# A change to a kernel

A Trainium2 kernel in Tile. Each change is traced through the code before it is run; then its result is given, and at the end why.

## The inputs

The reference program's inputs, by name, type and shape:

~~~text
x: float32 [4, 256, 128]
ctx_1024: float32 [4, 512, 128]
mask_BxS2_bk0: bool [4, 512]
mask_BxS2_bf1: bool [4, 512]
mask_1x1xSxS2_if1: int32 [1, 1, 256, 512]
L0_attn_W_qkv: float32 [128, 384]
L0_attn_b_qkv: float32 [384]
L0_attn_W_proj: float32 [128, 128]
L0_attn_b_proj: float32 [128]
L0_xattn_q_w: float32 [128, 128]
L0_xattn_q_b: float32 [128]
L0_xattn_kv_w: float32 [128, 256]
L0_xattn_kv_b: float32 [256]
L0_xattn_proj_w: float32 [128, 128]
L0_xattn_proj_b: float32 [128]
L0_ffn_gate_w: float32 [128, 32]
L0_ffn_shared_gate_w: float32 [128, 256]
L0_ffn_shared_up_w: float32 [128, 256]
L0_ffn_shared_down_w: float32 [256, 128]
L0_ffn_routed_gate_w: float32 [32, 128, 256]
L0_ffn_routed_up_w: float32 [32, 128, 256]
L0_ffn_routed_down_w: float32 [32, 256, 128]
L1_attn_Wqkv: float32 [384, 128]
L1_attn_Wout: float32 [128, 128]
L1_xattn_Wq: float32 [128, 128]
L1_xattn_bq: float32 [128]
L1_xattn_Wk: float32 [128, 128]
L1_xattn_bk: float32 [128]
L1_xattn_Wv: float32 [128, 128]
L1_xattn_bv: float32 [128]
L1_xattn_Wo: float32 [128, 128]
L1_xattn_bo: float32 [128]
L1_ffn_gate_w: float32 [8, 128]
L1_ffn_w1: float32 [8, 512, 128]
L1_ffn_w2: float32 [8, 128, 512]
L1_ffn_w3: float32 [8, 512, 128]
L2_attn_Wq: float32 [128, 128]
L2_attn_bq: float32 [128]
L2_attn_Wk: float32 [128, 128]
L2_attn_bk: float32 [128]
L2_attn_Wv: float32 [128, 128]
L2_attn_bv: float32 [128]
L2_attn_Wo: float32 [128, 128]
L2_attn_bo: float32 [128]
L2_xattn_gm: float32 [128]
L2_xattn_bm: float32 [128]
L2_xattn_gl: float32 [128]
L2_xattn_bl: float32 [128]
L2_xattn_Wq: float32 [128, 1024]
L2_xattn_Wk: float32 [128, 1024]
L2_xattn_Wv: float32 [128, 1024]
L2_xattn_Wo: float32 [1024, 128]
L2_ffn_gate_w: float32 [8, 128]
L2_ffn_w1: float32 [8, 128, 512]
L2_ffn_b1: float32 [8, 512]
L2_ffn_w2: float32 [8, 512, 128]
L2_ffn_b2: float32 [8, 128]
L3_attn_mask: bool [1, 1, 256, 256]
L3_attn_Wq_down: float32 [32, 128]
L3_attn_Wkv_down: float32 [32, 128]
L3_attn_Wq_up: float32 [128, 32]
L3_attn_Wk_up: float32 [128, 32]
L3_attn_Wv_up: float32 [128, 32]
L3_attn_Wout: float32 [128, 128]
L3_xattn_Wq: float32 [128, 128]
L3_xattn_bq: float32 [128]
L3_xattn_Wk: float32 [128, 128]
L3_xattn_bk: float32 [128]
L3_xattn_Wv: float32 [128, 128]
L3_xattn_bv: float32 [128]
L3_xattn_Wo: float32 [128, 128]
L3_xattn_bo: float32 [128]
L3_ffn_w1: float32 [512, 128]
L3_ffn_w2: float32 [128, 512]
~~~

## The kernel

This version passes the check below. Parts that the changes do not touch are left out, as marked.

~~~python
from contextlib import ExitStack, contextmanager
import numpy as np
import concourse.bass as bass
import concourse.tile as tile
from concourse import mybir
from concourse._compat import with_exitstack
F32 = mybir.dt.float32
BF16 = mybir.dt.bfloat16
U8 = mybir.dt.uint8
I32 = mybir.dt.int32
U32 = mybir.dt.uint32
AF = mybir.ActivationFunctionType
ALU = mybir.AluOpType
AX = mybir.AxisListType
PSUM = bass.MemoryType.PSUM
P = 128
B, S, D, H = 4, 256, 128, 16
NT = B * S // P
SK = 512
NKT = SK // P
HD = 8
SCALE8 = HD ** -0.5
# ... lines 23 to 29 stand in the diff
    p[..., :HD] = w.reshape(w.shape[0], 4, 4, HD)
    return p.reshape(w.shape[0], 512)
def _pad_bias(b):
    p = np.zeros((4, 4, 32), b.dtype)
    p[..., :HD] = b.reshape(4, 4, HD)
    return np.ascontiguousarray(p.reshape(4, P).T)
def _col(b):
    return b[:, None]
def _chunks(w):
    n = w.shape[0] // P
    return w.reshape(n, P, -1).transpose(1, 0, 2).reshape(P, -1)
def _cat(*parts):
    return np.ascontiguousarray(np.concatenate(parts, axis=1))
def _words(m):
    return np.ascontiguousarray(m).view(np.int32)
def _constants():
# ... lines 46 to 57 left out
    after = p[:, None] < p[None, :]
    upto = np.concatenate([after[:, :32], p[:, None] <= p[None, :32]], 1)
    parts = (ident, tril, m72, m4, iota, trig, gm, gs, p[:, None], after, upto)
    return _cat(*[a.astype(np.float32) for a in parts])
# ... lines 62 to 65 left out
def _layout(i):
# ... lines 67 to 69 left out
    a["ctx"] = f["ctx_1024"].reshape(B * SK, D)
    m = f["mask_BxS2_bk0"]
    a["mbk0"] = _words(m.reshape(1, B * SK))
    a["mbk0T"] = _words(m.reshape(B, NKT, P).transpose(2, 0, 1).reshape(P, B * NKT))
    m = f["mask_BxS2_bf1"]
    a["mbf1"] = _words(m.reshape(1, B * SK))
    a["mbf1T"] = _words(m.reshape(B, NKT, P).transpose(2, 0, 1).reshape(P, B * NKT))
    a["mif1"] = f["mask_1x1xSxS2_if1"].reshape(S, SK)
# ... lines 78 to 111 left out
    a["w3f"] = _cat(f["L3_ffn_w1"].T, _chunks(f["L3_ffn_w2"].T))
    a["rows"] = np.concatenate([
# ... lines 114 to 138 left out
def decoder(ctx: ExitStack, tc: tile.TileContext, dr, out):
    nc = tc.nc
    V, A, G, T = nc.vector, nc.scalar, nc.gpsimd, nc.tensor
    const = ctx.enter_context(tc.tile_pool(name="const", bufs=1))
    small = ctx.enter_context(tc.tile_pool(name="small", bufs=4))
# ... lines 144 to 146 left out
    psum = [None]
    def ps(tag):
        cols = 1024 if tag == "sc" else 512
        return psum[0].tile([P, cols], F32, tag=tag, name=tag, bufs=BANKS.get(tag, 2))
    @contextmanager
    def psum_pool(name):
        with tc.tile_pool(name=name, bufs=2, space=PSUM) as psum[0]:
            yield
    def load(name, dtype=F32, shape=None, src=None, pool=None, on=None):
        src = dr[name] if src is None else src
        shape = list(src.shape) if shape is None else shape
# ... lines 158 to 169 left out
    rows = load("rows", shape=[P, 12 * P], src=dr["rows"].to_broadcast([P, 12 * P]))
    cn = const.tile([P, B * NKT, D], F32, tag="cn", name="cn")
    nc.sync.dma_start(cn, dr["ctx"].rearrange("(t p) d -> p t d", p=P))
# ... lines 173 to 176 left out
    def row(n, m=1):
        return rows[:, n * P : (n + m) * P]
# ... lines 179 to 185 left out
    after = const.tile([P, P], BF16, tag="after", name="after")
# ... lines 187 to 192 left out
    G.memset(upto[:, P:], 10.0)
    V.tensor_copy(upto[:, :P], cst[:, _C_TRIL:_C_M72])
    onesb = const.tile([P, P], BF16, tag="onesb", name="onesb")
    G.memset(onesb, 1.0)
    iotab = const.tile([P, P], BF16, tag="iotab", name="iotab")
    V.tensor_copy(iotab, iota)
    V.tensor_copy(after, cst[:, _C_AFTER:_C_UPTO])
    V.tensor_copy(upto_bf, cst[:32, _C_UPTO:_C_END])
    slots = const.tile([32, 8], F32, tag="slots", name="slots")
    V.tensor_scalar(slots, iota[:32, :8], float(P), None, ALU.mult)
    halves = const.tile([P, 2], F32, tag="halves", name="halves")
    G.memset(halves, -0.5)
# ... lines 205 to 211 left out
    def normalise(srcs, dsts, on=None):
        n = len(srcs)
        mv = small.tile([P, 2, 2], F32, tag="mv", name="mv")
        for i, s in enumerate(srcs):
            st = small.tile([P, 6], F32, tag="st", name="st")
            V.bn_stats(st, s)
            V.bn_aggr(mv[:, i, :], st)
        ve = small.tile([P, 2], F32, tag="ve", name="ve")
        G.tensor_scalar(ve[:, :n], mv[:, :n, 1], EPS, None, ALU.add)
        rs = small.tile([P, 2], F32, tag="rs", name="rs")
        G.tensor_tensor(rs[:, :n], ve[:, :n], halves[:, :n], ALU.pow)
        for i, (s, d) in enumerate(zip(srcs, dsts)):
            (on or V).tensor_scalar(
                d, s, mv[:, i, 0:1], rs[:, i : i + 1], ALU.subtract, ALU.mult
            )
    def transposed(srcs, dst, move=evacuate, tag="pt"):
        for c in range(0, len(srcs), 4):
            some = srcs[c : c + 4]
            tp = ps(tag)
            for i, s in enumerate(some):
                T.transpose(tp[:, i * P : (i + 1) * P], s, ident)
            move(dst[:, c * P : (c + len(some)) * P], tp[:, : len(some) * P])
    def normalised_T(b, pool, dst=None, keep=None, tag="pt", on=None):
        if dst is None:
            dst = pool.tile([P, S], F32, tag="xnT", name="xnT", bufs=3)
        xn = []
        for i in range(2):
            n = keep[2 * b + i] if keep else pool.tile([P, D], F32, tag="xn", name="xn", bufs=4)
            xn.append(n)
        normalise([x[2 * b], x[2 * b + 1]], xn, on)
        transposed(xn, dst, tag=tag)
        return dst
    cT = const.tile([P, B * SK], F32, tag="cT", name="cT")
    def padded_queries(pool, ps_, bias, scale):
        qT = pool.tile([P, 4, S], F32, tag="qT", name="qT")
        pv = ps_.rearrange("p (g s) -> p g s", g=4)
        for g in range(4):
            V.tensor_scalar(qT[:, g, :], pv[:, g, :], bias[:, g : g + 1], scale, ALU.add, ALU.mult)
        return qT
    def project(w, rhs, n=4):
        acc = ps("sc")
        for g in range(n):
            T.matmul(
                acc[:, g * S : (g + 1) * S], lhsT=w[:, g * P : (g + 1) * P], rhs=rhs,
# ... lines 256 to 263 stand in the diff
        oT = pool.tile([P, P], F32, tag="oT", name="oT")
        transposed([o], oT)
        y = ps("ms")
        T.matmul(y[:, :P], lhsT=oT, rhs=wo, start=True, stop=True)
        V.tensor_tensor(x[t], x[t], y[:, :P], ALU.add)
    def divided(pool, po, n, d):
        pv = po[:, : n * (d + 1)].rearrange("p (h e) -> p h e", h=n)
        rd = small.tile([P, H], F32, tag="rd", name="rd")
        V.reciprocal(rd[:, :n], pv[:, :, d])
        o = pool.tile([P, n * d], F32, tag="o", name="o")
        V.tensor_tensor(
            o.rearrange("p (h d) -> p h d", h=n), pv[:, :, :d],
            rd[:, :n].unsqueeze(2).to_broadcast([P, n, d]), ALU.mult,
        )
        return o
    def probs_T(pool, p, n):
        blocks = []
        for c in range(0, n, 4):
            m = min(4, n - c)
            tp = ps("pt")
            for i in range(m):
                T.transpose(tp[:, i * P : (i + 1) * P], p[:, (c + i) * P : (c + i + 1) * P], ident)
            sb = pool.tile([P, 512], F32, tag="pT", name="pT", bufs=4)
            evacuate(sb[:, : m * P], tp[:, : m * P])
            blocks += [sb[:, i * P : (i + 1) * P] for i in range(m)]
        return blocks
    def add_bias(t, n):
        G.tensor_tensor(x[t], x[t], row(n), ALU.add)
    def attn_pool(st, name):
        return st.enter_context(tc.tile_pool(name=name, bufs=2))
    def key_mask(pool, name, keep):
        rows_ = pool.tile([P, B * SK // 4], I32, tag="mrow", name="mrow", bufs=1)
        nc.sync.dma_start(rows_, dr[name].to_broadcast([P, B * SK // 4]))
        cols = pool.tile([P, B * NKT // 4], I32, tag="mcol", name="mcol", bufs=1)
        nc.sync.dma_start(cols, dr[name + "T"])
        out = []
        for t, dtype in ((rows_, BF16), (cols, F32)):
            t = t.bitcast(U8)
            m = pool.tile(list(t.shape), dtype, tag=f"n{t.shape[1]}", name=f"n{t.shape[1]}", bufs=1)
            if keep:
                V.tensor_scalar(m, t, 0.0, NEG, ALU.is_equal, ALU.mult)
            else:
                V.tensor_scalar(m, t, NEG, None, ALU.mult)
            out.append(m)
        return out
    def spread(fns, start, end):
        n = len(fns)
        return [(start + (end - start) * (i + 0.5) / n, f) for i, f in enumerate(fns)]
    def call(f, *args):
        return lambda *more: f(*args, *more)
    class Unit:
        def __init__(u, b, nk, weights, prelude, context, q_bias=None, k_bias=None, v_bias=None,
                     rows_mask=None, row_mask=None, cols_mask=None, key_bias=None, clip=False):
            u.b, u.nk, u.weights, u.prelude, u.context = b, nk, weights, prelude, context
# ... lines 318 to 324 stand in the diff
            t = pool.tile([P, n_keys // P, H, 32], F32, tag=f"v{i}", name=f"v{i}", bufs=1)
            V.memset(t, 0.0)
            V.memset(t[:, :, :, HD : HD + 1], 1.0)
            vbuf.append(t)
            t = pool.tile([P, 2, 4, 32], BF16, tag=f"mp{i}", name=f"mp{i}", bufs=1)
            V.memset(t, 0.0)
            mbuf.append(t)
# ... lines 332 to 338 stand in the diff
            else:
                A.activation(q, acc, AF.Identity, bias=u.q_bias, scale=SCALE8)
            u.qm = pool.tile([P, 4, S], F32, tag="qm", name="qm", bufs=3)
# ... lines 342 to 348 stand in the diff
            else:
# ... lines 350 to 356 stand in the diff
                    start=True, stop=True,
                )
            src = vp[:, : u.nk].rearrange("p (t h d) -> p t h d", t=u.nkt, h=H)
            dst = u.v[:, : u.nkt, :, :HD]
            if u.v_bias is None:
                V.tensor_copy(dst, src)
            else:
                bias = u.v_bias.rearrange("p (h d) -> p h d", h=H)
# ... lines 365 to 370 stand in the diff
                sc = ps("s1").rearrange("p (h k) -> p h k", h=per)
                def mask(j=j, sc=sc):
                    T.matmul(
                        sc[:, 0, :], lhsT=onesb[32 * j : 32 * j + 1, :],
                        rhs=u.row_mask[32 * j : 32 * j + 1, :], start=True, stop=False,
                    )
                def score(i, r=r, sc=sc):
                    T.matmul(
                        sc[:, i, :], lhsT=u.qm[r, g + i, qt * P : (qt + 1) * P], rhs=u.kc[r, :],
                        start=u.row_mask is None, stop=True,
                    )
                def read(j=j, sc=sc):
                    if u.rows_mask is None:
                        V.tensor_reduce(u.mx[:, qt, j, g : g + per], sc, AX.X, ALU.max)
                        return
                    for i in range(per):
                        junk = pool.tile([P, SK], BF16, tag="junk", name="junk")
                        V.tensor_tensor_reduce(
                            junk[:, : u.nk], sc[:, i, :], u.rows_mask(qt), 1.0, -3e38, ALU.add,
                            ALU.max, accum_out=u.mx[:, qt, j, g + i : g + i + 1],
                        )
                steps = [call(score, i) for i in range(per)]
                if u.row_mask is not None:
                    steps = [mask] + steps
                head.append(steps[0])
                tail += steps[1:]
                reads.append(read)
            return [], head, tail, reads
        def parts(u):
            mp = mbuf[u.n % 2]
            V.tensor_copy(mp[:, :, :, 0:4], u.mx)
            r1 = small.tile([P, 2, 4, 4], F32, tag="r1", name="r1")
# ... lines 403 to 409 stand in the diff
                )
            u.mT = pool.tile([P, S], BF16, tag="mT", name="mT")
            evacuate(u.mT, tp[:, :S])
        def columns_of(u, gp, kt, half):
            first = kt * P if u.clip else 0
            masks, heads, reads = [], [[], [], []], []
            for j, r in row_tiles(half):
                sc = ps("s1").rearrange("p (g q) -> p g q", g=2)[:, :, first:]
# ... lines 418 to 422 left out
                def less(i, j=j, sc=sc):
                    r = slice(32 * j, 32 * j + 12)
                    T.matmul(
                        sc[:, i, :], lhsT=selg[r, gp + i, :], rhs=u.mT[r, :],
                        start=u.cols_mask is None and i == 0, stop=False,
                    )
                def score(r=r, sc=sc):
                    T.matmul(
                        sc, lhsT=u.kc[r, kt * P : (kt + 1) * P], rhs=u.qm[r, gp : gp + 2, first:],
                        start=u.clip, stop=True,
                    )
                def read(j=j, sc=sc):
                    p = u.pr[gp, kt, j] = pool.tile([P, 2, S], F32, tag="pr", name="pr", bufs=12)
                    dst = p[:, :, first:]
                    if u.clip:
                        cl = pool.tile([P, 2, S], F32, tag="cl", name="cl", bufs=4)[:, :, first:]
                        V.scalar_tensor_tensor(
                            cl, sc, -10.0,
                            upto[:, : S - first].unsqueeze(1).to_broadcast([P, 2, S - first]),
# ... lines 442 to 444 left out
                    elif u.key_bias is None:
# ... lines 446 to 448 left out
                if u.cols_mask is not None:
                    masks.append(mask)
                if not u.clip:
                    heads[0].append(call(less, 0))
                    heads[1].append(call(less, 1))
                heads[2].append(score)
                reads.append(read)
            return masks, heads[0] + heads[1] + heads[2], [], reads
        def weighted(u, gp, kt, i):
            if kt + i == 0:
                u.po[gp] = ps("o1").rearrange("p (g q) -> p g q", g=2)
            first = kt * P if u.clip else 0
            for j in range(4):
                T.matmul(
                    u.po[gp][32 * j : 32 * j + 32, i, first:], lhsT=u.v[:, kt, 4 * j + gp + i, :],
                    rhs=u.pr[gp, kt, j][:, i, first:], start=kt + i == 0, stop=kt + i == u.nkt,
                )
            if kt + i == u.nkt:
                u.os = pool.tile([P, 2, S], F32, tag="os", name="os")
                A.copy(u.os, u.po[gp])
# ... lines 469 to 475 stand in the diff
                    T.transpose(tp[:, n * P : (n + 1) * P], u.os[:, i, qt * P : (qt + 1) * P], ident)
            tv = tp.rearrange("p (t g j d) -> p t g j d", t=2, g=2, j=4)
            rd = small.tile([P, 2, 2, 4], F32, tag="rd4", name="rd4")
            V.reciprocal(rd, tv[:, :, :, :, HD])
            for qt in range(2):
                V.tensor_tensor(
                    u.on[:, qt, :, gp : gp + 2, :].rearrange("p j g d -> p g j d"),
                    tv[:, qt, :, :, :HD],
                    rd[:, qt].unsqueeze(3).to_broadcast([P, 2, 4, HD]), ALU.mult,
                )
# ... lines 486 to 495 stand in the diff
                    rhs=u.weights[3], start=True, stop=True,
                )
            V.tensor_tensor(
                xs[:, 2 * u.b : 2 * u.b + 2, :], xs[:, 2 * u.b : 2 * u.b + 2, :],
                y[:, :S].rearrange("p (t d) -> p t d", t=2), ALU.add,
            )
        def prelude(u):
            return [call(f, u) for f in u.prelude] + [call(queries, u), call(keys, u)]
# ... lines 504 to 510 stand in the diff
        def beat(*steps):
            made = [f(half) for f, half in steps]
            for k in range(3):
                for m in made:
                    for f in m[k]:
                        f()
# ... lines 517 to 550 stand in the diff
                at = (i + 1) / len(columns) + 1.01 * step
                late += [(at, call(weighted, u, gp, kt, 0)), (at + step, call(weighted, u, gp, kt, 1))]
                if kt == u.nkt - 1:
# ... lines 554 to 573 stand in the diff
            own, late, step = back(n)
            run(own + front(n) + carried + [i for i in late if i[0] < 1.0])
            following = 1.0
            if n + 1 < len(units):
                following = units[n].nkt / units[n + 1].nkt
            carried = [((at - 1.0) * following, f) for at, f in late if at >= 1.0]
        run(carried)
    def scaled(pool, bias):
        t = pool.tile([P, 1], F32, tag="qb", name="qb", bufs=2)
        V.tensor_scalar(t, bias, SCALE8, None, ALU.mult)
        return t
    def self_units(pool, w, biased, clip, first_row):
# ... lines 586 to 592 stand in the diff
        return [
            Unit(
                b, S, [w[:, i * P : (i + 1) * P] for i in range(4)], [source],
                lambda u, i: u.source[:, i * P : (i + 1) * P], clip=clip,
                **dict(q_bias=q_bias, k_bias=w[:, 513:514], v_bias=row(first_row)) if biased else {},
            )
            for b in range(B)
        ]
# ... lines 601 to 607 stand in the diff
            u.key_source = cT[:, u.b * SK : (u.b + 1) * SK]
            context(u.b)
        return [
            Unit(
                b, SK, [w[:, i * P : (i + 1) * P] for i in range(4)], [source, key_source],
                lambda u, i: u.key_source[:, i * P : (i + 1) * P],
                q_bias=q_bias, k_bias=w[:, 513:514], v_bias=row(first_row),
                **{k: m(b) for k, m in masks.items()},
            )
            for b in range(B)
        ]
    def low_rank_units(pool, w, **masks):
# ... lines 620 to 627 stand in the diff
            u.source, u.key_source = u.latent[0:32, :], u.latent[32:64, :]
        weights = [up[0:32, 0:128], up[32:64, 0:128], up[32:64, 128:256], w[:, 64:192]]
        return [
            Unit(
                b, S, weights, [source], lambda u, i: u.latent[32:64, i * P : (i + 1) * P], **masks
            )
            for b in range(B)
        ]
    def all_normalised_T(pool, keep=None, tag="pt"):
        xnT = pool.tile([P, NT * P], F32, tag="xnT", name="xnT", bufs=1)
        for b in range(B):
            normalised_T(b, pool, dst=xnT[:, b * S : (b + 1) * S], keep=keep, tag=tag)
        return xnT
    def logits_of(pool, xnT, w, n, tag="ms"):
        lp = ps(tag)
        for t in range(NT):
            T.matmul(
                lp[:, t * n : (t + 1) * n], lhsT=xnT[:, t * P : (t + 1) * P], rhs=w,
# ... lines 646 to 648 left out
        A.copy(lg, lp[:, : NT * n].rearrange("p (t e) -> p t e", t=NT))
        return lg
    def top(pool, lg, k):
        mx = pool.tile([P, NT, 8], F32, tag="mx", name="mx", bufs=1)
        ix = pool.tile([P, NT, 8], U32, tag="ix", name="ix", bufs=1)
        n = lg.shape[2]
        for t in range(NT):
            V.max(mx[:, t, :], lg[:, t, :])
            V.max_index(ix[:, t, :], mx[:, t, :], lg[:, t, :])
# ... lines 658 to 660 left out
        for i in range(k):
# ... lines 662 to 666 left out
            hot.append(oh)
        return mx, hot
    def blocks_of(pool, hots, size, widths):
        n_e = hots[0].shape[2]
        n = len(hots) * NT
        hb = pool.tile([P, n, n_e], BF16, tag="hb", name="hb", bufs=1)
        for i, h in enumerate(hots):
            V.tensor_copy(hb[:, i * NT : (i + 1) * NT, :], h)
        sums = small.tile([P, 32], F32, tag="hsum", name="hsum")[:, :n_e]
        V.tensor_reduce(sums, hb.rearrange("p t e -> p e t"), AX.X, ALU.add)
        sumsb = small.tile([P, 32], BF16, tag="hsumb", name="hsumb")[:, :n_e]
        V.tensor_copy(sumsb, sums)
        count = ps("t")[:n_e, :1]
        T.matmul(count, lhsT=sumsb, rhs=onesb[:, :1], start=True, stop=True)
        rank = ps("g")[:, : n * n_e]
        T.matmul(rank, lhsT=after, rhs=hb.rearrange("p t e -> p (t e)"), start=True, stop=False)
# ... lines 683 to 688 left out
        cs = small.tile([32, 1], F32, tag="cs", name="cs")[:n_e]
        V.tensor_copy(cs, count)
        nb = small.tile([32, 8], F32, tag="nb", name="nb")[:n_e]
        V.tensor_scalar(nb, slots[:n_e], cs, None, ALU.is_lt)
        V.tensor_reduce(cs, nb, AX.X, ALU.add)
        nbb = small.tile([32, P], BF16, tag="nbb", name="nbb")[:n_e]
        V.tensor_scalar(nbb, onesb[:n_e], cs, None, ALU.mult)
        cum = ps("t")[:, :64]
        T.matmul(cum, lhsT=nbb, rhs=upto_bf[:n_e], start=True, stop=True)
        base = small.tile([P, 32], F32, tag="base", name="base")[:, :n_e]
        V.tensor_scalar(base, cum[:, :n_e], float(P), None, ALU.mult)
        to = pool.tile([P, n, n_e], F32, tag="to", name="to", bufs=1)
        V.tensor_tensor(
            to, rank.rearrange("p (t e) -> p t e", t=n),
            base.unsqueeze(1).to_broadcast([P, n, n_e]), ALU.add,
        )
        V.tensor_tensor(to, to, hb, ALU.mult)
        slot = small.tile([P, 16], F32, tag="slot", name="slot")[:, :n]
        V.tensor_reduce(slot, to, AX.X, ALU.add)
        index = small.tile([P, 16], I32, tag="index", name="index", bufs=1)[:, :n]
        V.tensor_copy(index, slot)
        split = small.tile([P, 2, 16], I32, tag="split", name="split")[:, :, :n]
# ... lines 711 to 756 left out
    def mixture(pool, n_e, hots, weights, rows_, wh, wd, activate, biases=None):
# ... lines 758 to 765 left out
        groups = [range(b, min(b + 4, size)) for b in range(0, size, 4)]
# ... lines 767 to 779 left out
        def rows_T(b):
            tp = ps("t")[:, :P]
# ... lines 782 to 799 left out
        def turned(b):
            tp = ps("t")
# ... lines 802 to 862 left out
        unsettled.extend(call(settle, b) for b in range(B))
# ... lines 864 to 876 left out
    def ffn0(wh):
        with ExitStack() as st:
# ... lines 879 to 881 left out
            xnT = all_normalised_T(pool, keep=[xn[:, t, :] for t in range(NT)], tag="t")
# ... lines 883 to 916 left out
    def ffn1(wh, wd):
        with ExitStack() as st:
            pool = expert_pools(st, "ffn1")
            xn = pool.tile([P, NT, D], F32, tag="xna", name="xna", bufs=1)
            xnT = all_normalised_T(pool, keep=[xn[:, t, :] for t in range(NT)], tag="t")
            mx, hots = top(pool, logits_of(pool, xnT, gates[:, 32:40], 8, tag="t"), 2)
# ... lines 923 to 934 left out
    def ffn2():
        with ExitStack() as st:
# ... lines 937 to 949 left out
            xnT = all_normalised_T(pool, keep=[xn[:, t, :] for t in range(NT)], tag="t")
# ... lines 951 to 954 left out
            pr = pool.tile([P, NT, 8], F32, tag="pr", name="pr", bufs=1)
# ... lines 956 to 960 left out
            mx, hots = top(pool, pr, 2)
# ... lines 962 to 975 left out
    def strided_attention():
        w = w1x
        nj = SK // 16
        with ExitStack() as st:
# ... lines 980 to 983 left out
            kp = ps("ms")
# ... lines 985 to 999 left out
            vp = ps("ms")
# ... lines 1001 to 1023 left out
            for b in range(B):
                xnT = normalised_T(b, pool)
                qT = padded_queries(pool, project(w[:, 0:512], xnT), w[:, 1280:1284], SCALE8)
                for qt in range(2):
# ... lines 1028 to 1044 left out
                    po = ps("ms")
# ... lines 1046 to 1051 left out
    def linear_attention():
        w = w2a
        with ExitStack() as st:
            pool = attn_pool(st, "l2a")
            aT = pool.tile([P, S, B], F32, tag="aT", name="aT", bufs=1)
            for b in range(B):
                settle()
                xnT = normalised_T(b, pool)
                feats, vals = [], []
                for i in range(2):
                    pp = ps("ms")
                    T.matmul(
                        pp[:, :384], lhsT=xnT[:, i * P : (i + 1) * P], rhs=w[:, 0:384],
# ... lines 1065 to 1067 left out
                    V.tensor_tensor(
                        qk.rearrange("p h d -> p (h d)"), pp[:, :256], row(6, 2), ALU.add
                    )
                    v = pool.tile([P, H, HD + 1], F32, tag="v", name="v", bufs=4)
                    G.memset(v[:, :, HD : HD + 1], 1.0)
                    V.tensor_tensor(
                        v[:, :, :HD], pp[:, 256:384].rearrange("p (h d) -> p h d", h=H),
                        row(8).rearrange("p (h d) -> p h d", h=H), ALU.add,
                    )
                    m = small.tile([P, 32], F32, tag="m32", name="m32")
                    V.tensor_reduce(m, qk, AX.X, ALU.max)
                    V.tensor_tensor(
                        qk, qk, m.unsqueeze(2).to_broadcast([P, 32, HD]), ALU.subtract
                    )
                    A.activation(qk, qk, AF.Exp)
                    r = small.tile([P, 32], F32, tag="r32", name="r32")
                    V.tensor_reduce(r, qk, AX.X, ALU.add)
                    V.reciprocal(r, r)
                    V.tensor_tensor(qk, qk, r.unsqueeze(2).to_broadcast([P, 32, HD]), ALU.mult)
                    cq = pool.tile([P, 32, HD], F32, tag="cq", name="cq")
                    V.tensor_scalar(cq, qk, -1.0, 1.0, ALU.mult, ALU.add)
                    f = pool.tile([P, 2, 2, H, 2, HD], F32, tag="f", name="f", bufs=4)
                    for br, src in enumerate((qk, cq)):
                        for s in range(2):
                            for z in range(2):
# ... lines 1093 to 1095 left out
                                if z == 0:
                                    G.tensor_scalar(dst, part, c, None, ALU.mult)
                                else:
                                    V.tensor_scalar(dst, part, c, None, ALU.mult)
                    feats.append(f.rearrange("p z b h s d -> p z b (h s d)"))
                    vals.append(v)
                kvp = ps("ms")
# ... lines 1103 to 1113 left out
                V.tensor_tensor(
                    kv, kvp[:, :288].rearrange("p (n c) -> p n c", n=4),
                    m72.unsqueeze(1).to_broadcast([P, 4, 72]), ALU.mult,
                )
                for i in range(2):
# ... lines 1119 to 1121 left out
                    po = ps("ms")
                    for n in range(4):
                        T.matmul(
                            po[:, n * 72 : (n + 1) * 72], lhsT=fT[:, n * P : (n + 1) * P],
                            rhs=kv[:, n, :], start=True, stop=True,
                        )
                    pv = po[:, :288].rearrange("p (h e) -> p h e", h=32)
                    z = small.tile([P, 32], F32, tag="z32", name="z32")
                    V.tensor_scalar(z, pv[:, :, HD], 1e-6, None, ALU.max)
                    V.reciprocal(z, z)
                    o2 = pool.tile([P, 2, P], F32, tag="o2", name="o2")
                    V.tensor_tensor(
                        o2.rearrange("p b (h d) -> p (b h) d", h=H), pv[:, :, :HD],
                        z.unsqueeze(2).to_broadcast([P, 32, HD]), ALU.mult,
                    )
                    o = pool.tile([P, P], F32, tag="o", name="o")
                    V.tensor_tensor(o, o2[:, 0, :], o2[:, 1, :], ALU.add)
# ... lines 1139 to 1144 stand in the diff
                y = ps("ms")
                T.matmul(
                    y[:, :P], lhsT=flat[:, t * P : (t + 1) * P], rhs=w[:, 384:512],
                    start=True, stop=True,
                )
                V.tensor_tensor(x[t], x[t], y[:, :P], ALU.add)
    def latent_attention():
        w = w2x
        hd = 64
        nk = SK + S
        nkt = nk // P
        gm, bm, gl, bl = (w[:, 4096 + i : 4097 + i] for i in range(4))
        units = [(b, f) for b in range(B) for f in range(2)]
        hrow = [slice(0, hd), slice(hd, P)]
        with ExitStack() as st:
# ... lines 1160 to 1163 left out
            G.memset(nought, 0.0)
            lbuf = []
            for i in range(2):
                t = pool.tile([P, 2, 2, hd], BF16, tag=f"lp{i}", name=f"lp{i}", bufs=1)
                G.memset(t, 0.0)
                lbuf.append(t)
            kvT, kT, qT, v, lT, oT = {}, {}, {}, {}, {}, {}
            def gained(gain, bias):
                return lambda d, s: V.tensor_scalar(d, s, gain, bias, ALU.mult, ALU.add)
            def norms(b):
                kvT[b] = pool.tile([P, nk], F32, tag="kvT", name="kvT")
                cl = [pool.tile([P, D], F32, tag="xn", name="xn", bufs=6) for _ in range(4)]
                for i in range(0, 4, 2):
                    normalise([cn[:, 4 * b + i, :], cn[:, 4 * b + i + 1, :]], cl[i : i + 2])
                transposed(cl, kvT[b][:, :SK], gained(gm, bm), tag="f")
# ... lines 1179 to 1181 left out
                transposed(xl, kvT[b][:, SK:], gained(gl, bl), tag="f")
            def keys_and_queries(u, c):
                b, f = units[u]
                wc = slice((4 * f + c) * P, (4 * f + c + 1) * P)
                wq, wk = w[:, 0:1024][:, wc], w[:, 1024:2048][:, wc]
# ... lines 1187 to 1189 left out
                T.matmul(kp, lhsT=wk, rhs=kvT[b][:, :SK], start=True, stop=True)
                evacuate(k[:, :SK], kp)
                kp = ps("f")
                T.matmul(kp[:, :S], lhsT=wk, rhs=kvT[b][:, SK:], start=True, stop=True)
                T.matmul(kp[:, S:], lhsT=wq, rhs=kvT[b][:, SK:], start=True, stop=True)
                evacuate(k[:, SK:], kp[:, :S])
                A.activation(q, kp[:, S:], AF.Copy, scale=SCALE64)
            def values_of(u, kt):
# ... lines 1198 to 1200 left out
                vp = ps("f")
                T.matmul(
                    vp, lhsT=kvT[b][:, kt * P : (kt + 1) * P],
                    rhs=w[:, 2048 + 512 * f : 2048 + 512 * (f + 1)], start=True, stop=True,
                )
                evacuate(v[u][:, kt, :], vp)
            tops = {}
            def rows_of(u, c, step):
                b, f = units[u]
                if c == 0 and step == 0:
# ... lines 1211 to 1213 left out
                if step == 0:
                    tops["mx"] = small.tile([P, 2, 2, 2], F32, tag="mxl", name="mxl")
# ... lines 1216 to 1219 left out
                mx, ss = tops["mx"], tops["sc"]
                ntop, total = tops[u]
                sc = [ps("f") for _ in range(2)]
                if step == 0:
# ... lines 1224 to 1254 left out
            def parts(u):
                ntop, total = tops[u]
                ls = small.tile([P, 2, 2, 4], F32, tag="mx", name="mx")
                A.activation(ls, total, AF.Ln)
                V.tensor_tensor(ls, ls, ntop, ALU.subtract)
                mp = lbuf[u % 2]
# ... lines 1261 to 1265 left out
                tp = psum[0].tile([P, 1024], BF16, tag="f", name="f", bufs=3)
# ... lines 1267 to 1272 left out
            pr, po = {}, {}
            def probabilities(u, g, kt):
# ... lines 1275 to 1289 left out
                for h in range(2):
                    p = pr[u, g, kt, h] = pool.tile([P, 2, S], F32, tag="pr", name="pr", bufs=6)
                    if kt < NKT:
                        A.activation(
                            p, sc[h], AF.Exp, bias=neg1T[:, NKT * b + kt : NKT * b + kt + 1]
# ... lines 1295 to 1297 left out
            def weighted(u, g, kt):
                b, f = units[u]
                if kt == 0:
                    po[u, g] = ps("o").rearrange("p (c q) -> p c q", c=2)
                for i in range(2):
                    for h in range(2):
                        n = 2 * (2 * g + i) + h
                        T.matmul(
                            po[u, g][hrow[h], i, :], lhsT=v[u][:, kt, n * hd : (n + 1) * hd],
                            rhs=pr[u, g, kt, h][:, i, :], start=kt + i == 0, stop=kt + i == nkt,
                        )
                if kt == nkt - 1:
                    if g == 0:
                        oT[u] = pool.tile([P, 4, S], F32, tag="oT", name="oT", bufs=3)
                    V.tensor_copy(oT[u][:, 2 * g : 2 * g + 2, :], po[u, g])
            def project_out(u, qt):
                b, _ = units[u]
                y = ps("f")
                for c in range(8):
                    T.matmul(
                        y[:, :P], lhsT=oT[u - 1 + c // 4][:, c % 4, qt * P : (qt + 1) * P],
                        rhs=w[:, 3072 + c * P : 3072 + (c + 1) * P], start=c == 0, stop=c == 7,
                    )
                V.tensor_tensor(x[2 * b + qt], x[2 * b + qt], y[:, :P], ALU.add)
# ... lines 1322 to 1326 left out
            def front(u):
                out = []
                if u + 1 < len(units):
                    out += spread(all_of(rows_of, u + 1, range(4), range(3)), 0.0, 0.75)
                    out += [(0.76, lambda: parts(u + 1))]
                    out += spread(all_of(values_of, u + 1, range(nkt)), 0.1, 0.95)
                if u + 2 < len(units):
                    if u % 2 == 0:
                        out += [(0.05, lambda: norms(units[u + 2][0]))]
                    out += spread(all_of(keys_and_queries, u + 2, range(4)), 0.2, 1.0)
                return out
            def back(u):
                turns = [(g, kt) for g in range(2) for kt in range(nkt)]
                fns = []
                for i, (g, kt) in enumerate(turns):
                    fns.append(lambda g=g, kt=kt: probabilities(u, g, kt))
                    late = (u, *turns[i - 1]) if i else (u - 1, 1, nkt - 1)
                    if late[0] >= 0:
                        fns.append(lambda a=late: weighted(*a))
                    if i in (1, 2) and u and units[u - 1][1] == 1:
                        fns.append(lambda qt=i - 1: project_out(u - 1, qt))
                return spread(fns, 0.0, 1.0)
            def run(items):
                for _, f in sorted(items, key=lambda i: i[0]):
# ... lines 1351 to 1353 left out
                keys_and_queries(0, c)
            first = spread(all_of(rows_of, 0, range(4), range(3)), 0.0, 0.9)
            first += spread(all_of(values_of, 0, range(nkt)), 0.0, 1.0)
            first += spread(all_of(keys_and_queries, 1, range(4)), 0.0, 1.0)
            run(first + [(0.9, lambda: parts(0))])
            for u in range(len(units)):
                run(back(u) + front(u))
            u = len(units) - 1
# ... lines 1362 to 1394 stand in the diff
                V.tensor_scalar(am, am, EPS, None, ALU.max)
                sc = small.tile([P, 1], F32, tag="qs", name="qs")
                V.reciprocal(sc, am)
                V.tensor_scalar(sc, sc, 127.0, None, ALU.mult)
                un = small.tile([P, 1], F32, tag="un", name="un")
                V.reciprocal(un, sc)
                V.tensor_tensor(un, un, ws[:, m : m + 1], ALU.mult)
                q = pool.tile([P, n * P], F32, tag=f"q{n}", name=f"q{n}")
                V.tensor_scalar(q, src, sc, MAGIC, ALU.mult, ALU.add)
                V.tensor_scalar(q, q, MAGIC + 127.0, MAGIC - 128.0, ALU.min, ALU.max)
                qT = pool.tile([P, n * P], BF16, tag=f"qT{n}", name=f"qT{n}")
                transposed(
                    [q[:, i * P : (i + 1) * P] for i in range(n)], qT,
                    lambda d, s: V.tensor_scalar(d, s, MAGIC, None, ALU.subtract),
                )
                return qT, un
            for t in range(NT):
# ... lines 1412 to 1415 left out
                T.matmul(hp, lhsT=qT, rhs=wq[0], start=True, stop=True)
                h = pool.tile([P, 512], F32, tag="h", name="h")
                A.activation(h, hp, AF.Gelu, scale=un)
                qT, un = quantise(h, 4, 1)
                y = ps("ms")
                for ic in range(4):
                    T.matmul(
                        y[:, :P], lhsT=qT[:, ic * P : (ic + 1) * P],
                        rhs=wq[1][:, ic * P : (ic + 1) * P], start=ic == 0, stop=ic == 3,
                    )
# ... lines 1426 to 1432 stand in the diff
        mi = pool.tile([P, n, k], I32, tag="mi", name="mi", bufs=1)
        nc.sync.dma_start(mi, dr[name].rearrange("(t p) k -> p t k", p=P))
        src = mi.bitcast(U8) if words else mi
        m = pool.tile(list(src.shape), BF16, tag=f"n{name}", name=f"n{name}", bufs=1)
        V.tensor_scalar(m, src, 0.0, NEG, ALU.is_equal, ALU.mult)
        return m
    def layer_0(wh):
        with ExitStack() as st:
# ... lines 1441 to 1447 left out
            units += cross_units(
                pool, w0x, 2, context_T,
                row_mask=lambda b: neg0[:, b * SK : (b + 1) * SK],
                key_bias=lambda b: lambda kt: neg0T[:, NKT * b + kt : NKT * b + kt + 1],
            )
            woven(pool, units, SK)
    def layer_1(loads):
        with ExitStack() as st:
# ... lines 1456 to 1458 left out
            units[2].prelude.append(loads)
            woven(pool, units, S)
    def layer_3():
        with ExitStack() as st:
# ... lines 1463 to 1465 left out
            mf, mfT = added_mask(pool, "mif1", 2, False), added_mask(pool, "mif1T", NKT, False)
# ... lines 1467 to 1473 left out
            woven(pool, units, SK)
# ... lines 1475 to 1482 left out
    late = ctx.enter_context(tc.tile_pool(name="late", bufs=1))
    w = {}
    with tc.tile_pool(name="e1", bufs=1) as experts:
        def loads(u):
            for k in ("w1x", "e1h", "e1d", "w2a", "w2x", "w3a", "w3x", "w3f"):
                w[k] = load(k, pool=experts if k[0] == "e" else late, on=A)
        layer_1(loads)
        w1x, w2a, w2x, w3a, w3x, w3f = (w[k] for k in ("w1x", "w2a", "w2x", "w3a", "w3x", "w3f"))
# ... lines 1491 to 1499 left out
def kernel(**inputs):
# ... lines 1501 to 1504 left out
    dr = {
        k: nc.dram_tensor(f"in_{k}", a.shape, mybir.dt.from_np(a.dtype), kind="ExternalInput").ap()
# ... lines 1507 to 1513 left out
~~~

## The check

Each version is built for the chip and then run in the instruction-level simulator with its race detector on. The run must end, and the outputs must be finite and agree with the reference within bounds. A version can fail by a data race, a semaphore race, a deadlock, NaN or inf, wrong values, a read of memory that it has not written, or a refusal by the build. The simulator fills memory that was never written with NaN and refuses most reads of bytes that still belong to an earlier tile. Tile gives a tile its slot at its first write; tiles of one tag take their slots in the order in which the code first writes them, while other ready work may be reordered; a deadlock over slots is found when the kernel is built.

## Change 1, to the kernel above

~~~diff
--- before.py
+++ after.py
@@ -23,7 +23,7 @@
 SCALE64 = 64 ** -0.5
 EPS = 1e-5
 NEG = -1e30
-BANKS = {"s1": 5, "o1": 1, "f": 3, "s": 4, "o": 1, "g": 4}
+BANKS = {"s1": 7, "o1": 1, "f": 3, "s": 4, "o": 1, "g": 4}
 MAGIC = 12582912.0
 def _pad_heads(w):
     p = np.zeros((w.shape[0], 4, 4, 32), w.dtype)
@@ -256,8 +256,8 @@
                 start=True, stop=True,
             )
         return acc
-    def product(lhsT, rhs):
-        acc = ps("ms")[:, : rhs.shape[1]]
+    def product(lhsT, rhs, tag):
+        acc = ps(tag)[:, : rhs.shape[1]]
         T.matmul(acc, lhsT=lhsT, rhs=rhs, start=True, stop=True)
         return acc
     def finish(pool, t, o, wo):
@@ -318,7 +318,7 @@
             u.q_bias, u.k_bias, u.v_bias = q_bias, k_bias, v_bias
             u.rows_mask, u.row_mask, u.cols_mask = rows_mask, row_mask, cols_mask
             u.key_bias, u.clip, u.nkt = key_bias, clip, nk // P
-            u.pr, u.po = {}, {}
+            u.mx, u.pr, u.po = None, {}, {}
     def woven(pool, units, n_keys):
         vbuf, mbuf = [], []
         for i in range(2):
@@ -332,7 +332,7 @@
         def row_tiles(half):
             return [(j, slice(32 * j, 32 * j + 32)) for j in (2 * half, 2 * half + 1)]
         def queries(u):
-            acc = product(u.weights[0], u.source)
+            acc = product(u.weights[0], u.source, "s1")
             q = pool.tile([P, S], F32, tag="q", name="q")
             if u.q_bias is None:
                 A.activation(q, acc, AF.Copy, scale=SCALE8)
@@ -342,7 +342,7 @@
             for g in range(4):
                 G.tensor_scalar(u.qm[:, g, :], q, gmask[:, g : g + 1], None, ALU.mult)
         def keys(u):
-            acc = product(u.weights[1], u.key_source)
+            acc = product(u.weights[1], u.key_source, "s1")
             u.kc = pool.tile([P, u.nk], F32, tag="kc", name="kc", bufs=3)
             if u.k_bias is None:
                 A.copy(u.kc, acc)
@@ -350,7 +350,7 @@
                 A.activation(u.kc, acc, AF.Identity, bias=u.k_bias)
         def values(u):
             u.v = vbuf[u.n % 2]
-            vp = ps("ms")
+            vp = ps("s1")
             for i in range(u.nkt):
                 T.matmul(
                     vp[:, i * P : (i + 1) * P], lhsT=u.context(u, i), rhs=u.weights[2],
@@ -365,6 +365,8 @@
                 for i in range(u.nkt):
                     V.tensor_tensor(dst[:, i], src[:, i], bias, ALU.add)
         def rows_of(u, qt, g, half):
+            if u.mx is None:
+                u.mx = small.tile([P, 2, 4, 4], F32, tag="mx", name="mx")
             per = 512 // u.nk
             head, tail, reads = [], [], []
             for j, r in row_tiles(half):
@@ -403,7 +405,9 @@
             V.tensor_tensor(r1, u.mx, mp[:, :, :, 0:4], ALU.subtract)
             V.tensor_copy(mp[:, :, :, 4:8], r1)
             V.tensor_tensor(mp[:, :, :, 8:12], r1, mp[:, :, :, 4:8], ALU.subtract)
-            tp = psum[0].tile([P, 1024], BF16, tag="ms", name="ms")
+        def parts_T(u):
+            mp = mbuf[u.n % 2]
+            tp = psum[0].tile([P, 1024], BF16, tag="s1", name="s1", bufs=BANKS["s1"])
             for qt in range(2):
                 T.transpose(
                     tp[:, qt * P : (qt + 1) * P], mp[:, qt].rearrange("p j c -> p (j c)"), identb
@@ -469,7 +473,7 @@
         def divided_by_sums(u, gp):
             if gp == 0:
                 u.on = pool.tile([P, 2, 4, 4, HD], F32, tag="on", name="on")
-            tp = ps("ms")
+            tp = ps("s1")
             for qt in range(2):
                 for i in range(2):
                     n = 2 * qt + i
@@ -486,10 +490,10 @@
         def transposed_result(u):
             u.oT = pool.tile([P, S], F32, tag="oT", name="oT")
             transposed(
-                [u.on[:, qt].rearrange("p j g d -> p (j g d)") for qt in range(2)], u.oT, tag="ms"
+                [u.on[:, qt].rearrange("p j g d -> p (j g d)") for qt in range(2)], u.oT, tag="s1"
             )
         def added(u):
-            y = ps("ms")
+            y = ps("s1")
             for qt in range(2):
                 T.matmul(
                     y[:, qt * P : (qt + 1) * P], lhsT=u.oT[:, qt * P : (qt + 1) * P],
@@ -504,7 +508,6 @@
         def groups_of_rows(u):
             if u.clip:
                 return []
-            u.mx = small.tile([P, 2, 4, 4], F32, tag="mx", name="mx")
             return [call(rows_of, u, qt, g) for qt in range(2) for g in range(0, 4, 512 // u.nk)]
         def groups_of_columns(u):
             return [call(columns_of, u, gp, kt) for gp in (0, 2) for kt in range(u.nkt)]
@@ -517,34 +520,48 @@
             for pair in zip(*[m[3] for m in made]):
                 for f in pair:
                     f()
-        def beats(columns, rows):
-            both = min(len(columns), len(rows))
+        def halved(groups):
+            return [(f, h) for f in groups for h in range(2)]
+        def beats(columns, rows, u):
+            columns, rows = [(f, 1 - h) for f, h in columns], list(rows)
+            more = abs(len(columns) - len(rows)) // 2
+            most = max(len(columns), len(rows)) - more
             out = []
-            for n in range(both):
-                out += [(call(beat, (rows[n], h), (columns[n], 1 - h))) for h in range(2)]
-            rest = [call(beat, (f, 0), (f, 1)) for f in columns[both:] + rows[both:]]
-            if rest:
-                n = len(out) / len(rest)
-                mixed = []
-                for i, f in enumerate(rest):
-                    mixed += out[round(i * n) : round((i + 1) * n)] + [f]
-                out = mixed
+            for n in range(most):
+                before = len(rows)
+                if (n + 1) * more // most > n * more // most:
+                    longer = max(columns, rows, key=len)
+                    step = call(beat, longer.pop(0), longer.pop(0))
+                else:
+                    step = call(beat, rows.pop(0), columns.pop(0))
+                out.append(((n + 0.5) / most, step))
+                if u and not u.clip and len(rows) <= after(u) < before:
+                    out.append(((n + 0.6) / most, call(parts, u)))
+                    out.append(((n + 1.6) / most, call(parts_T, u)))
+            return out, most
+        LEAD = 2
+        def rows_in(n):
+            out = []
+            if n + 1 < len(units):
+                out += halves_of_rows[n + 1][LEAD:]
+            if n + 2 < len(units):
+                out += halves_of_rows[n + 2][:LEAD]
             return out
+        def after(u):
+            return LEAD if u.n + 1 < len(units) else 0
         def front(n):
             out = []
+            lead = LEAD / (2 * len(groups_of_columns(units[n])))
             if n + 2 < len(units):
-                out += spread(prelude(units[n + 2]), 0.05, 0.8)
+                out += spread(prelude(units[n + 2]), 0.0, 0.95 - lead)
             if n + 1 < len(units):
-                out += [(0.75, call(values, units[n + 1]))]
-                if not units[n + 1].clip:
-                    out += [(1.0, call(parts, units[n + 1]))]
+                out += [(0.6, call(values, units[n + 1]))]
             return out
         def back(n):
             u = units[n]
             columns = groups_of_columns(u)
-            rows = groups_of_rows(units[n + 1]) if n + 1 < len(units) else []
-            out = beats(columns, rows)
-            step = 1.0 / len(out)
+            out, most = beats(halved(columns), rows_in(n), units[n + 1] if n + 1 < len(units) else None)
+            step = 1.0 / most
             late = []
             for i in range(len(columns)):
                 gp, kt = 2 * (i // u.nkt), i % u.nkt
@@ -554,20 +571,19 @@
                     late += [(at + 2 * step, call(divided_by_sums, u, gp))]
             at = late[-1][0]
             late += [(at + step, call(transposed_result, u)), (at + 2 * step, call(added, u))]
-            return spread(out, 0.0, 1.0), late, step
+            return out, late, step
         def run(items):
             for _, f in sorted(items, key=lambda i: i[0]):
                 f()
         for n, u in enumerate(units):
             u.n = n
+        halves_of_rows = [halved(groups_of_rows(u)) for u in units]
         for f in prelude(units[0]) + [call(values, units[0])]:
             f()
         first = []
         if len(units) > 1:
-            first += spread(prelude(units[1]), 0.0, 1.0)
-        if not units[0].clip:
-            first += spread(beats([], groups_of_rows(units[0])), 0.0, 1.0)
-            first += [(1.0, call(parts, units[0]))]
+            first += spread(prelude(units[1]), 0.0, 0.8)
+        first += beats([], halves_of_rows[0] + halves_of_rows[1][:LEAD], units[0])[0]
         run(first)
         carried = []
         for n in range(len(units)):
@@ -586,7 +602,7 @@
         q_bias = scaled(pool, w[:, 512:513]) if biased else None
         def source(u):
             settle()
-            u.source = u.key_source = normalised_T(u.b, pool, tag="ms", on=G)
+            u.source = u.key_source = normalised_T(u.b, pool, tag="s1", on=G)
             if biased:
                 add_bias(2 * u.b, first_row + 1)
                 add_bias(2 * u.b + 1, first_row + 1)
@@ -601,7 +617,7 @@
     def cross_units(pool, w, first_row, context, **masks):
         q_bias = scaled(pool, w[:, 512:513])
         def source(u):
-            u.source = normalised_T(u.b, pool, tag="ms", on=G)
+            u.source = normalised_T(u.b, pool, tag="s1", on=G)
             add_bias(2 * u.b, first_row + 1)
             add_bias(2 * u.b + 1, first_row + 1)
         def key_source(u):
@@ -620,8 +636,8 @@
         up = w[:, 192:448]
         def source(u):
             settle()
-            xnT = normalised_T(u.b, pool, tag="ms", on=G)
-            lp = ps("ms")
+            xnT = normalised_T(u.b, pool, tag="s1", on=G)
+            lp = ps("s1")
             T.matmul(lp[:64, :S], lhsT=w[:, 0:64], rhs=xnT, start=True, stop=True)
             u.latent = pool.tile([64, S], F32, tag="lat", name="lat", bufs=3)
             evacuate(u.latent, lp[:64, :S])
@@ -1139,6 +1155,7 @@
                     tp = ps("pt")
                     T.transpose(tp[:, :P], o, ident)
                     V.tensor_copy(aT[:, i * P : (i + 1) * P, b], tp[:, :P])
+            wq3.extend(ternary_weights(pool))
             flat = aT.rearrange("p l b -> p (l b)")
             for t in range(NT):
                 add_bias(t, 9)
@@ -1362,33 +1379,37 @@
             weighted(u, 1, nkt - 1)
             for qt in range(2):
                 project_out(u, qt)
+    wq3 = []
+    def ternary_weights(pool):
+        ones = pool.tile([P, P], F32, tag="ones", name="ones", bufs=1)
+        G.memset(ones, 1.0)
+        sums = small.tile([P, 2], F32, tag="sums", name="sums")
+        for m in range(2):
+            V.tensor_reduce(
+                sums[:, m : m + 1], w3f[:, m * 512 : (m + 1) * 512], AX.X, ALU.add,
+                apply_absolute_value=True,
+            )
+        tot = ps("ms")
+        T.matmul(tot[:, 0:2], lhsT=ones, rhs=sums, start=True, stop=True)
+        ws = late.tile([P, 2], F32, tag="ws", name="ws")
+        V.tensor_scalar(ws, tot[:, 0:2], 1.0 / (P * 512), EPS, ALU.mult, ALU.max)
+        wr = small.tile([P, 2], F32, tag="wr", name="wr")
+        V.reciprocal(wr, ws)
+        wq = []
+        for m in range(2):
+            q = pool.tile([P, 512], F32, tag="wt", name="wt", bufs=1)
+            V.tensor_scalar(
+                q, w3f[:, m * 512 : (m + 1) * 512], wr[:, m : m + 1], MAGIC, ALU.mult, ALU.add
+            )
+            V.tensor_scalar(q, q, MAGIC + 1.0, MAGIC - 1.0, ALU.min, ALU.max)
+            qb = late.tile([P, 512], BF16, tag=f"wq{m}", name=f"wq{m}")
+            V.tensor_scalar(qb, q, MAGIC, None, ALU.subtract)
+            wq.append(qb)
+        return wq, ws
     def quantised_ffn():
         with ExitStack() as st:
             pool = st.enter_context(tc.tile_pool(name="l3f", bufs=3))
-            ones = pool.tile([P, P], F32, tag="ones", name="ones", bufs=1)
-            G.memset(ones, 1.0)
-            sums = small.tile([P, 2], F32, tag="sums", name="sums")
-            for m in range(2):
-                V.tensor_reduce(
-                    sums[:, m : m + 1], w3f[:, m * 512 : (m + 1) * 512], AX.X, ALU.add,
-                    apply_absolute_value=True,
-                )
-            tot = ps("ms")
-            T.matmul(tot[:, 0:2], lhsT=ones, rhs=sums, start=True, stop=True)
-            ws = small.tile([P, 2], F32, tag="ws", name="ws")
-            V.tensor_scalar(ws, tot[:, 0:2], 1.0 / (P * 512), EPS, ALU.mult, ALU.max)
-            wr = small.tile([P, 2], F32, tag="wr", name="wr")
-            V.reciprocal(wr, ws)
-            wq = []
-            for m in range(2):
-                q = pool.tile([P, 512], F32, tag="wt", name="wt", bufs=2)
-                V.tensor_scalar(
-                    q, w3f[:, m * 512 : (m + 1) * 512], wr[:, m : m + 1], MAGIC, ALU.mult, ALU.add
-                )
-                V.tensor_scalar(q, q, MAGIC + 1.0, MAGIC - 1.0, ALU.min, ALU.max)
-                qb = pool.tile([P, 512], BF16, tag=f"wq{m}", name=f"wq{m}", bufs=1)
-                V.tensor_scalar(qb, q, MAGIC, None, ALU.subtract)
-                wq.append(qb)
+            wq, ws = wq3
             def quantise(src, n, m):
                 am = small.tile([P, 1], F32, tag="am", name="am")
                 V.tensor_reduce(am, src, AX.X, ALU.max, apply_absolute_value=True)
@@ -1426,7 +1447,7 @@
                 V.scalar_tensor_tensor(x[t], y[:, :P], un, x[t], ALU.mult, ALU.add)
     def context_T(b):
         transposed(
-            [cn[:, NKT * b + i, :] for i in range(NKT)], cT[:, b * SK : (b + 1) * SK], tag="ms"
+            [cn[:, NKT * b + i, :] for i in range(NKT)], cT[:, b * SK : (b + 1) * SK], tag="s1"
         )
     def added_mask(pool, name, n, words):
         k = dr[name].shape[1]
~~~

### Trace

1. The hunks in order.
- `BANKS["s1"]` goes from 5 to 7 banks.
- `product` takes a tag; `queries`, `keys`, `values` move their PSUM tiles from "ms" to "s1".
- `u.mx` starts as None and is allocated inside `rows_of`, no longer in `groups_of_rows`.
- `parts` is split; `parts_T` holds the bf16 transpose, tag "s1".
- `divided_by_sums`, `transposed_result`, `added`: "ms" to "s1".
- `halved`, a new `beats`, `LEAD`, `rows_in`, `after`, `front`, `back`, `first`: a new emission order with two row halves of unit n+2 led into window n.
- The `source` functions and `context_T`: "ms" to "s1".
- `ternary_weights` is lifted into `linear_attention`; `ws`, `wq0`, `wq1` go to `late`; `ones`, `wt` to "l2a"; `wt` bufs 2 to 1.

2. PSUM space. Before: s1 5 + o1 1 + ms 2 = 8 banks. After: 7 + 1 = 8, the count the Trainium skill page "PSUM — Partial Sum Buffer" gives per partition. The `parts_T` tile is 1024 × 2 B = 2 KiB, one bank, with the same bufs as `ps("s1")`. Every printed "ms" inside `woven` is converted; the layer bodies are partly left out.

3. Do the seven s1 slots suffice? A beat takes two halves, each with two `ps("s1")` tiles: four slots, all read at the end of the same beat by `for pair in zip(*[m[3] for m in made])`. Every other s1 tile is written and read within one function. At most four s1 tiles wait on a reader at once, against seven slots, so no slot cycle forms.

4. Does `beats` pop from an empty list? Halves: columns are 8 for nk = 256 and 16 for nk = 512; rows are 8, 16, or 0 for clip units. Each unclipped unit after unit 0 gives halves − 2 to one window and 2 to the one before, and unit 0 gives all its halves to `first`, so all counts are even.
- columns 8, rows 8: more 0, most 8, eight mixed beats.
- columns 16, rows 14 (no unit n+2): more 1, most 15; the double beat is n = 14, when columns holds 2 and rows 0.
- columns 8, rows 16: more 4, most 12; doubles at n = 2, 5, 8, 11. Lengths (columns, rows): (6,14), (6,12), (4,10), (4,8), (2,6), (2,4), (0,2), (0,0). Exact.
- last unit, rows 0: more = most, all doubles from columns.
- `first`, rows 10: more 5, most 5, all doubles from rows.
No pop fails.

5. Are both halves of a column group emitted before `weighted`? It is placed at (i+1)/len(columns) + 1.01·step. With 8/8, group i ends at (2i+1.5)/8, before (2i+2)/8. With 8/16 (step 1/12), columns are popped at n = 0, 1, 3, 4, 6, 7, 9, 10; group 0 ends at 0.125 against 0.334, group 3 at 0.875 against 1.08. With 16/14, group i ≤ 6 ends at (2i+1.5)/15, below (i+1)/8; group 7 at 0.967. With 16/8 (4 groups of doubles at n = 2, 5, 8, 11): group 0 ends at n = 1, group 1 at n = 2, group 2 at n = 4, group 7 at n = 11 (0.958), all ahead of their readers.

6. Do the 12 "pr" slots hold? Each half takes 2. In 8/8, the last reader of group i sits at (i+1)/4 + 0.251; by then beats up to (2i+4)/8 are emitted, that is groups i and i+1, complete at n = 2i+3. Live: groups i and i+1, 8 tiles. In 16/8, group 1's last reader is at 0.25 + 0.167 = 0.417; beats n ≤ 4 have emitted groups 0 to 2, group 0 freed at 0.292. Group 0 at 0.292 is level with beat n = 3 (0.2917): groups 0, 1 and half of 2, 10 tiles. Group 4's reader at 0.792: beats n ≤ 9 (0.7917) have popped 10 + 3 = 13 halves, so groups 4, 5 and half of 6, 10 tiles. Across a window, group 7's reader is carried to 0.167·following, beside at most three new halves: 4 + 6 = 10, plus group 6's last reader at 0.04, which runs before or beside the first beat. The count stays at or under 12.

7. Are `parts` and `parts_T` placed after all rows and before `less`? The trigger `len(rows) <= after(u) < before` fires once, when only the two led halves remain. In 8/8 that is n = 5: `parts` at 0.7, `parts_T` at 0.825. In `first` with rows 10: n = 3, times 0.72 and 0.92. For the last unit `after` is 0, n = 13 of 15, `parts_T` at 0.973; with columns 8, rows 6: more 1, most 7, rows empty at n = 5, `parts_T` at 0.94. `out` is run whole in its window, so `u.mT` exists before window n+1. If unit n+2 is clipped and unit n+1 is not, the trigger would fire with two of n+1's halves unwritten; if unit 0 were unclipped and unit 1 clipped, likewise. The lists of units are left out.

8. Are `qm` and `kc` of unit n+2 emitted before its led rows? The led halves are the last two row pops. The prelude ends at 0.95 − lead; `keys` is the last entry. Columns 8: end 0.7, `keys` below 0.62, led rows at 0.81 (8/8) or 0.96 (8/16). Columns 16: end 0.825; with 4 entries `keys` at 0.72; 16/16 leads at 0.906; 16/8 pops rows at n = 0, 1, 3, 4, 6, 7, 9, 10, so leads at 0.79 and 0.875, after 0.72 (0.69 with 3 entries). In `first`, `keys` is at or below 0.72, leads at 0.9. Three `qm` and `kc` slots cover units n, n+1, n+2.

9. The name `after`. `def after(u)` is local to `woven` and shadows the tile only there; `blocks_of` still resolves `lhsT=after` to the decoder's tile.

10. `vbuf` reuse. `values(n+1)` at 0.6 overwrites the buffer of unit n−1, whose last `weighted` is carried to 2.01·step·following. Step 1/8, following 1: 0.25. Step 1/12, following 2: 0.33. Both lie before 0.6. `mbuf[n%2]` is read by `parts_T(n)` one window before `parts(n+2)` writes it.

11. Residual order. The prelude of n+2 now starts at 0.0; `source` reads `x` of its batch. Carried `added(n−1)` targets unit n−1, three units back, a different batch when batches cycle by 4. The unit of the same batch, n−2, was finished by its carry in window n−1.

12. `ternary_weights`. `wq3` and `late` are decoder names bound before `linear_attention` is called; `w3f` is bound after `layer_1(loads)`. The call sits after the batch loop, once, so `wq, ws = wq3` unpacks two items. `ps("ms")` is a tag already in use there. With `wt` at one slot, the second `q` waits for `qb`'s read, emitted earlier. `late` grows by 2 × 1024 B plus `ws`, "l2a" by 512 + 2048 B; the totals cannot be formed.

13. Weighing. No fault is certain from the printed lines. The riskiest new access is the led `rows_of` reading `u.kc` of unit n+2, closed by `spread(prelude(units[n + 2]), 0.0, 0.95 - lead)`. Open risks are SBUF growth in `late`, an unconverted "ms" in hidden lines, and a clip unit after an unclipped one. The forecast is a pass.

Verdict before the run: it passes the check (chance of passing: 72 in 100).

### Result

The version passed the check. It also gave the right result on a Trainium2 chip.

## Why change 1 passed

A near version read memory that it had not written, or went out of bounds:

~~~text
RuntimeError: Attempt to read data for sbuf tensor mx_1064 (id: 160) accessed memory that's potentially conflicting with
  - mx_188 (line 369, id: 47)
~~~

From that version to this one (the hunks that bear on the fault; 4 others are left out):

~~~diff
--- before.py
+++ after.py
@@ -527,11 +529,15 @@
             out = []
             for n in range(most):
+                before = len(rows)
                 if (n + 1) * more // most > n * more // most:
                     longer = max(columns, rows, key=len)
-                    out.append(call(beat, longer.pop(0), longer.pop(0)))
+                    step = call(beat, longer.pop(0), longer.pop(0))
                 else:
-                    out.append(call(beat, rows.pop(0), columns.pop(0)))
-            assert not columns and not rows
-            return out
+                    step = call(beat, rows.pop(0), columns.pop(0))
+                out.append(((n + 0.5) / most, step))
+                if u and not u.clip and len(rows) <= after(u) < before:
+                    out.append(((n + 0.6) / most, call(parts, u)))
+                    out.append(((n + 1.6) / most, call(parts_T, u)))
+            return out, most
         LEAD = 2
         def rows_in(n):
@@ -542,4 +548,6 @@
                 out += halves_of_rows[n + 2][:LEAD]
             return out
+        def after(u):
+            return LEAD if u.n + 1 < len(units) else 0
         def front(n):
             out = []
@@ -549,12 +557,10 @@
             if n + 1 < len(units):
                 out += [(0.6, call(values, units[n + 1]))]
-                if not units[n + 1].clip:
-                    out += [(1.001 - lead, call(parts, units[n + 1]))]
             return out
         def back(n):
             u = units[n]
             columns = groups_of_columns(u)
-            out = beats(halved(columns), rows_in(n))
-            step = 1.0 / len(out)
+            out, most = beats(halved(columns), rows_in(n), units[n + 1] if n + 1 < len(units) else None)
+            step = 1.0 / most
             late = []
             for i in range(len(columns)):
~~~

`parts` reads all of `u.mx` (`V.tensor_copy(mp[:, :, :, 0:4], u.mx)`), so it must be emitted after the unit's last `rows_of` half. This rule comes from the code: a read is ordered only behind writes emitted before it.

The near version placed it by a fixed time, `(1.001 - lead, call(parts, units[n + 1]))`, with `lead` taken from the column count. With 8 column halves and 16 row halves, `most` is 12 and `parts` sits at 0.751. Beats up to n = 8 (0.708) leave 4 row halves, 2 of them the unit's own, written at 0.792 and 0.875. For a last unit with 16 columns and 14 rows, `parts` at 0.876 precedes the final half at 0.9. The unwritten part of `mx` still belongs to an earlier tile, since the tag `mx` has four slots in `small`. That matches the message: `mx_1064` against `mx_188`. The first case is likely the one met; the unit lists are left out.

The passing version counts pops instead. `len(rows) <= after(u) < before` fires on the beat that takes the unit's last half and puts `parts` at `(n + 0.6) / most`, just behind it: n = 10, 0.883. `after` returns 0 when no unit follows. The near version on a chip: not run.

The trace in hindsight. Step 7 decided it, though it skipped the 8-column, 16-row window, and step 13 named `u.kc` as riskiest, not the read of `u.mx`.

Step 5 is false in "below (i+1)/8": that holds for i ≤ 2; group 3 ties at 0.5, group 6 ends at 0.9 against 0.875. The added 1.01·step (0.942) keeps the order. Step 6 is false in "at 0.04": a 16/8 window is followed by a unit with `following` 2, so group 6's last reader runs at 0.085, behind the first beat (0.0625 in 8/8); the peak at this crossing is still 10 tiles. Step 10 is false in "one window before": `parts_T(n)` runs in window n−1 and `parts(n+2)` in window n+1, two windows later.

Steps 2, 7, 11 and 12 rested on left-out lines. The pass settles the leftover "ms", SBUF space and clip-order doubts.

To carry over. When a hand-ordered emission list moves the writers of a tile filled in pieces, compute the position of the whole-tile reader against the last writer for every combination of list lengths, the final unit included.
